# A change to a kernel

A Trainium2 kernel in raw Bass. Each change is traced through the code before it is run; then its result is given, and at the end why.

## The inputs

From the reference program:

~~~python
kernel_name = 'mk_adaln_d1_jaxref_r4_c7d84d'
~~~

The reference program's inputs, by name, type and shape:

~~~text
L0_attn_x: float32 [2, 2048, 256]
L0_attn_Wqkv: float32 [256, 256]
L0_attn_temp: float32 [16, 1]
L0_attn_Wout: float32 [256, 256]
L0_attn_bout: float32 [256]
L0_ffn_g1: float32 [256]
L0_ffn_g2: float32 [256]
L0_ffn_Wq: float32 [256, 256]
L0_ffn_Wkc: float32 [64, 256]
L0_ffn_Wvc: float32 [64, 256]
L0_ffn_Wo: float32 [256, 256]
L0_ffn_Wr: float32 [8, 256]
L0_ffn_expert_bias: float32 [8]
L0_ffn_sW1: float32 [256, 256]
L0_ffn_sW2: float32 [256, 256]
L0_ffn_sW3: float32 [256, 256]
L0_ffn_eW1: float32 [8, 256, 256]
L0_ffn_eW2: float32 [8, 256, 256]
L0_ffn_eW3: float32 [8, 256, 256]
L0_c: float32 [2, 256]
L0_wmod: float32 [256, 1536]
~~~

## The kernel

This version passes the check below. Parts that the changes do not touch are left out, as marked.

~~~python
from contextlib import ExitStack
import concourse.bass as bass
from concourse import mybir
ALU = mybir.AluOpType
ACT = mybir.ActivationFunctionType
F32 = mybir.dt.float32
F32R = mybir.dt.float32r
AX = mybir.AxisListType.X
P = 128
D = 256
NB = 2
NT = 16
S = 2048
# ... lines 14 to 19 stand in the diff
        self.nc, self.ctx = nc, ctx
        self.q = {k: [] for k in ("pe", "act", "dve", "pool", "sp")}
        self.sem = {k: ctx.enter_context(nc.semaphore("s_" + k)) for k in ("pe", "act", "dve", "pool")}
        self.n = {k: 0 for k in self.sem}
        self.dsem = 0
    def put(self, k, fn, waits):
        self.n[k] += 1
        self.q[k].append((flat(waits), fn, self.sem[k], 1))
        return (self.sem[k], self.n[k])
    def T(self, fn, *w):
        return self.put("pe", fn, w)
    def A(self, fn, *w):
        return self.put("act", fn, w)
    def V(self, fn, *w):
        return self.put("dve", fn, w)
    def G(self, fn, *w):
        return self.put("pool", fn, w)
    def counter(self):
        self.dsem += 1
        return [self.ctx.enter_context(self.nc.semaphore(f"d{self.dsem}")), 0]
    def dma(self, k, out, in_, *w, on=None):
        return self.start(k, lambda e: e.dma_start(out, in_), w, on)
    def start(self, k, fn, w, on=None):
        on = on or self.counter()
        on[1] += 1
        self.q[k].append((flat(w), fn, on[0], 16))
        return (on[0], 16 * on[1])
    def do(self, k, fn, *w):
        self.q[k].append((flat(w), fn, None, 0))
    def wait(self, k, *w):
        self.q[k].append((flat(w), None, None, 0))
    def play(self, k, eng):
        seen = {}
        for waits, fn, sem, inc in self.q[k]:
# ... lines 54 to 57 left out
            if fn is not None:
                ins = fn(eng)
                if sem is not None:
                    ins.then_inc(sem, inc)
# ... lines 62 to 71 left out
def bc(ap, n, axis):
    return ap.unsqueeze(axis).to_broadcast(list(ap.shape[:axis]) + [n] + list(ap.shape[axis:]))
# ... lines 74 to 76 left out
def _build(nc, ctx, I, out):
    pr = Prog(nc, ctx)
    T, A, V, G, dma = pr.T, pr.A, pr.V, pr.G, pr.dma
    def sb(name, shape, dt=F32, c=None):
        return (c or ctx).enter_context(nc.sbuf_tensor(name, shape, dt))
    PS = ctx.enter_context(nc.psum_tensor("PS", [P, 8, 512], F32))
    rel = {i: [] for i in range(8)}
    class Ring:
        def __init__(self, banks):
            self.banks, self.i = banks, 0
        def take(self):
            b = self.banks[self.i % len(self.banks)]
            self.i += 1
            return b
    ident = sb("ident", [P, P])
    X2 = sb("X2", [P, NB * NT, D])
    gb = sb("gb", [P, NB, D])
# ... lines 94 to 96 left out
    ssq2 = sb("ssq2", [P, NB * NT])
    rs2 = sb("rs2", [P, NB * NT])
    x1d = nc.dram_tensor("x1_scratch", [NB, S, D], F32, kind="Internal").ap()
    tri = sb("tri", [P, 2, P])
    ebB = sb("ebB", [P, NE])
    pri = sb("pri", [P, NE])
    thr = sb("thr", [1, NTI])
    wr = sb("wr", [P, 2, NE])
# ... lines 105 to 112 stand in the diff
    r_v = sb("r_v", [1, NTI])
    rm = sb("rm", [P, 8, NT])
    oh1 = sb("oh1", [P, NT, NE])
    oh2 = sb("oh2", [P, NT, NE])
    gate = sb("gate", [P, NB, 2, NT])
    slot = sb("slot", [P, NB, 2, NT], mybir.dt.int32)
# ... lines 119 to 125 stand in the diff
    t_tri = dma("act", tri[:, :, :], I["tri"])
    t_thr = dma("act", thr[:, :], I["thr"])
    t_wr0 = dma("act", wr[:, :, :], I["wrT"].rearrange("(c p) n -> p c n", p=P))
    t_eb = dma("act", ebB[:, :], I["ebias"].unsqueeze(0).to_broadcast([P, NE]))
    t_pri = dma("act", pri[:, :], I["pri"].unsqueeze(0).to_broadcast([P, NE]))
    t_g1 = dma("act", g1c[:, :], I["g1"])
    t_g2 = dma("act", g2c[:, :], I["g2"])
    t_e0 = V(lambda e: e.memset(eps[:, 0:1], EPS_LN))
# ... lines 134 to 140 stand in the diff
    cX = ExitStack()
    x = sb("x", [P, NB * NT, D], c=cX)
    rows = sb("rows", [P, NB, 4, D], c=cX)
    st = sb("st", [P, 4, 6], c=cX)
    mv = sb("mv", [P, NB * NT, 2], c=cX)
    sd = sb("sd", [P, NB * NT], c=cX)
    rs = sb("rs", [P, NB * NT], c=cX)
    xn = sb("xn", [P, 2, 4, D], c=cX)
# ... lines 149 to 153 left out
    gab = sb("gab", [P, NB, D], c=c1)
    boutB = sb("boutB", [P, D], c=c1)
    gtmp = sb("gtmp", [P, 2, D], c=c1)
    wqkv = sb("wqkv", [P, 2, D], c=c1)
    wout = sb("wout", [P, 2, D], c=c1)
    wouts = sb("wouts", [P, 2, NB, D], c=c1)
    mask = sb("mask", [P, 2, 16], c=c1)
    tempB = sb("tempB", [P, 16], c=c1)
    LB = sb("LB", [P, 2, NB, 16], c=c1)
# ... lines 163 to 194 left out
    def mod_cols(e):
        for i in range(2):
            for j in range(2):
                for k in range(2):
                    mm = e.matmul(PS[:, 0, (i * 2 + j) * 2:(i * 2 + j) * 2 + 2],
# ... lines 200 to 206 left out
    rel[0] = [t_modc]
    t_rows = []
    for b in range(NB):
        def mod_rows(e, b=b):
            for n in range(2):
                for k in range(2):
                    mm = e.matmul(PS[:, 2 + 2 * b + n, :], silB[:, k, b, :],
# ... lines 214 to 225 left out
        V(lambda e, b=b, pg=pg: e.tensor_copy(rows[:, b, 1, :], pg[:, 1, :]), t_mr)
# ... lines 227 to 232 left out
    ring = Ring([0, 1, 2, 3, 4, 5, 6, 7])
    def layernorm(g, src, tsrc, twrite):
        ts = slice(4 * g, 4 * g + 4)
        for i in range(4):
            ta = V(lambda e, i=i: e.bn_stats(st[:, i, :], src[:, 4 * g + i, :]), tsrc, ln_done[-1:])
# ... lines 238 to 251 left out
    for g in range(8):
# ... lines 253 to 255 left out
        for dc in range(2):
# ... lines 257 to 268 left out
        cols = slice(g * 512, g * 512 + 512)
        for oc in range(2):
            k = ring.take()
            def proj(e, oc=oc, k=k):
                for dc in range(2):
                    mm = e.matmul(PS[:, k, :], wqkv[:, dc, oc * P:oc * P + P], hT[:, dc, :], start=(dc == 0), stop=(dc == 1))
                return mm
            tm = T(proj, t_h, t_wq, rel[k])
            ta = A(lambda e, oc=oc, k=k, b=b, g=g, cols=cols: e.activation(
# ... lines 278 to 291 left out
    for b in range(NB):
# ... lines 293 to 300 left out
        def logits(e, b=b, pl=pl):
            for i in range(NT):
                for oc in range(2):
                    mm = e.matmul(pl[:, i, :], w2T[:, oc, b * S + i * P:b * S + i * P + P], LB[:, oc, b, :],
                                  start=(oc == 0), stop=(oc == 1))
            return mm
        tl = T(logits, t_lb, rel[k])
        t = V(lambda e, b=b, pl=pl: e.tensor_reduce(lm[:, b, :, 0], pl, AX, ALU.max), tl)
        t = V(lambda e, b=b, pl=pl: e.tensor_tensor(lg[:, :, :], pl, bc(lm[:, b, :, 0], 16, 2), ALU.subtract), t, lg_free)
        rel[k] = [t]
# ... lines 311 to 316 left out
        for g in range(4):
            cols = slice(b * S + g * 512, b * S + g * 512 + 512)
# ... lines 319 to 321 left out
            for oc in range(2):
                k = ring.take()
                def tr(e, oc=oc, k=k):
                    for i in range(4):
                        mm = e.transpose(PS[:, k, i * P:i * P + P], piE[:, i, oc * P:oc * P + P], ident[:, :])
# ... lines 327 to 353 left out
        for i in range(NT // 2):
            k = ring.take()
            def oproj(e, b=b, i=i, k=k):
                for j in range(2):
                    n = b * S + (2 * i + j) * P
                    for oc in range(2):
                        mm = e.matmul(PS[:, k, j * D:j * D + D], wT[:, oc, n:n + P], wouts[:, oc, b, :],
                                      start=(oc == 0), stop=(oc == 1))
                return mm
            t = T(oproj, t_wg, t_d, rel[k])
            n = b * NT + 2 * i
            t = V(lambda e, n=n, k=k: e.tensor_tensor(x[:, n:n + 2, :], PS[:, k, :].rearrange("p (t d) -> p t d", d=D),
                                                      x[:, n:n + 2, :], ALU.add), t, t_xp[b])
            rel[k] = [t]
            t_x1.append(t)
    t_p1 = [t_x1[-1], t_piT[1], t_pe, t]
    c1.close()
    t_sp = [dma("sp", tokens(x1d, b), x[:, b * NT:b * NT + NT, :], t_x1[8 * b + 7]) for b in range(NB)]
    t_h2 = []
    sq_prev = None
    for g in range(8):
        b = g // 4
        ts = slice(4 * g, 4 * g + 4)
        t_xn = layernorm(g, x, t_x1[2 * g + 1], xn_free[g % 2])
        t = V(lambda e, g=g, b=b: e.tensor_tensor(xn[:, g % 2, :, :], xn[:, g % 2, :, :], bc(rows[:, b, 2, :], 4, 1),
                                                  ALU.mult), t_xn)
        t = V(lambda e, g=g, b=b, ts=ts: e.tensor_tensor(X2[:, ts, :], xn[:, g % 2, :, :], bc(rows[:, b, 1, :], 4, 1),
                                                         ALU.add), t)
        for i in range(4):
            n = 4 * g + i
            sq = A(lambda e, g=g, i=i, n=n: e.activation(xn[:, g % 2, i, :], X2[:, n, :], ACT.Square,
                                                         accum_out=ssq2[:, n:n + 1]), t)
        xn_free[g % 2] = sq
        t = A(lambda e, ts=ts: e.activation(rs2[:, ts], ssq2[:, ts], ACT.Sqrt, bias=eps[:, 1:2], scale=1.0 / D), sq)
        t_h2.append(V(lambda e, ts=ts: e.reciprocal(rs2[:, ts], rs2[:, ts]), t))
    t_p2 = [t_h2[-1], sq, t_sp]
# ... lines 390 to 424 stand in the diff
        def job(i):
            n = b * NT + i
            s = cnt[0] % 2
            cnt[0] += 1
            k = ring.take()
            t = V(lambda e: e.tensor_scalar(nx[:, s, :], X2[:, n, :], rs2[:, n:n + 1], None, ALU.mult),
                  t_h2[n // 4], st_nx[s], t_p1, t_p2)
            def tr(e):
                for dc in range(2):
                    mm = e.transpose(PS[:, k, dc * P:dc * P + P], nx[:, s, dc * P:dc * P + P], ident[:, :])
                return mm
            t = T(tr, t, rel[k])
            st_nx[s] = t
            for dc in range(2):
                t2 = A(lambda e, dc=dc: e.activation(nxT[:, dc, i * P:i * P + P], PS[:, k, dc * P:dc * P + P], ACT.Copy,
                                                     scale=g1c[:, dc:dc + 1]), t, t_g1, nxT_free[b])
            rel[k] = [t2]
            t_nxT[b, i] = t2
        return [lambda i=i: job(i) for i in range(NT)]
    def k_jobs(b):
        def job(c):
            k = ring.take()
            def mmk(e):
                for dc in range(2):
                    mm = e.matmul(PS[:, k, :], wk[:, dc, :], nxT[:, dc, c * 512:c * 512 + 512], start=(dc == 0), stop=(dc == 1))
                return mm
            t = T(mmk, t_wk, t_nxT[b, 4 * c + 3], rel[k])
            cols = slice(c * 512, c * 512 + 512)
            ta = A(lambda e: e.activation(KA[0:64, b, cols], PS[0:64, k, :], ACT.Copy), t, t_p1, t_p2)
            ta = A(lambda e: e.activation(KB[0:64, b, cols], PS[0:64, k, :], ACT.Copy), t)
            th = V(lambda e: e.tensor_copy(ktm[64:128, :].bitcast(F32R), PS[64:128, k, :]), ta, ktm_free[0], t_p1, t_p2)
            tv = V(lambda e: e.tensor_tensor(KA[64:128, b, cols], PS[64:128, k, :], ktm[64:128, :], ALU.subtract), th)
            ktm_free[0] = tv
            rel[k] = [tv]
            t_k[b, c] = tv
        return [lambda c=c: job(c) for c in range(4)]
    def v_jobs(b):
        def job(c):
            k = ring.take()
            def mmv(e):
                for i in range(4):
                    for dc in range(2):
                        mm = e.matmul(PS[:, k, i * 64:i * 64 + 64], nxT[:, dc, (4 * c + i) * P:(4 * c + i + 1) * P],
                                      wv[:, dc, :], start=(dc == 0), stop=(dc == 1))
# ... lines 469 to 476 stand in the diff
    def q_jobs(b, pair):
        def job(c):
            k = ring.take()
            def mmq(e):
                for dc in range(2):
                    mm = e.matmul(PS[:, k, :], wqp[:, dc, pair * P:pair * P + P], nxT[:, dc, c * 512:c * 512 + 512],
                                  start=(dc == 0), stop=(dc == 1))
                return mm
            t = T(mmq, t_wqp, t_nxT[b, 4 * c + 3], rel[k])
# ... lines 486 to 524 stand in the diff
    t_X2 = {}
    def proj_jobs(bh):
        b, h = bh // 4, bh % 4
        def job(i):
            k = ring.take()
            s = i % 2
            n = b * NT + i
            t = T(lambda e: e.matmul(PS[:, k, 0:257], O[0:65, i * P:i * P + P], woa[0:65, h, :], start=True, stop=True),
                  t_O[bh, i // 8], t_woa, rel[k])
            O_free[i // 8] = [t]
            t = V(lambda e: e.reciprocal(rz[:, s, :], PS[:, k, 256:257]), t, rz_free[s], t_p1, t_p2)
            t = V(lambda e: e.scalar_tensor_tensor(X2[:, n, :], PS[:, k, 0:256], rz[:, s, :], X2[:, n, :],
                                                   ALU.mult, ALU.add), t, t_X2.get(n))
            rz_free[s] = t
            t_X2[n] = t
# ... lines 540 to 551 stand in the diff
            bk = SB[gs % 2]
# ... lines 553 to 602 stand in the diff
    t_gate = {}
    r_free = [None]
    sqt = [None]
    xT_free = [None, None]
    def b8(ap):
        return bc(ap, NE, 2)
    def norm_jobs(b):
        def job(i):
            n = b * NT + i
            s = cnt[0] % 2
            cnt[0] += 1
            sqt[0] = A(lambda e: e.activation(nx[:, s, :], X2[:, n, :], ACT.Square, accum_out=ssq2[:, n:n + 1]),
                       t_X2[n], st_nx[s], sqt[0])
            st_nx[s] = sqt[0]
        def close():
            ts = slice(b * NT, b * NT + NT)
            t = A(lambda e: e.activation(rs2[:, ts], ssq2[:, ts], ACT.Sqrt, bias=eps[:, 1:2], scale=1.0 / D), sqt[0],
                  (pr.sem["dve"], pr.n["dve"]))
# ... lines 621 to 627 stand in the diff
            k = ring.take()
            t = V(lambda e: e.tensor_scalar(nx[:, s, :], X2[:, n, :], rs2[:, n:n + 1], None, ALU.mult), t_rs[b], st_nx[s])
            def tr(e):
                for dc in range(2):
                    mm = e.transpose(PS[:, k, dc * P:dc * P + P], nx[:, s, dc * P:dc * P + P], ident[:, :])
                return mm
# ... lines 634 to 649 stand in the diff
        t = A(lambda e: e.activation(r_q[:, :, :], r_l[:, :, :], ACT.Exp), t)
        t = V(lambda e: e.tensor_reduce(rm[:, 1, :], r_q[:, :, :], AX, ALU.add), t)
        t = V(lambda e: e.reciprocal(rm[:, 1, :], rm[:, 1, :]), t)
        t = V(lambda e: e.tensor_tensor(r_q[:, :, :], r_q[:, :, :], b8(rm[:, 1, :]), ALU.mult), t)
        for r, (oh, col) in enumerate(((oh1, 2), (oh2, 3))):
            t = V(lambda e, col=col: e.tensor_reduce(rm[:, col, :], r_q[:, :, :], AX, ALU.max), t)
            t = V(lambda e, oh=oh, col=col: e.tensor_tensor(oh[:, :, :], r_q[:, :, :], b8(rm[:, col, :]), ALU.is_equal), t)
            t = V(lambda e, oh=oh: e.tensor_tensor(oh[:, :, :], oh[:, :, :], bc(pri[:, :], NT, 1), ALU.mult), t, t_pri)
            t = V(lambda e, oh=oh: e.tensor_reduce(rm[:, 4, :], oh[:, :, :], AX, ALU.max), t)
            t = V(lambda e, oh=oh: e.tensor_tensor(oh[:, :, :], oh[:, :, :], b8(rm[:, 4, :]), ALU.is_equal), t)
            if r == 0:
                t = V(lambda e: e.scalar_tensor_tensor(r_q[:, :, :], oh1[:, :, :], -4.0, r_q[:, :, :], ALU.mult, ALU.add), t)
        tm = V(lambda e: e.tensor_tensor(r_M[:, :, :], oh1[:, :, :].rearrange("p t e -> p e t"),
                                         oh2[:, :, :].rearrange("p t e -> p e t"), ALU.add), t)
        k = ring.take()
# ... lines 665 to 668 left out
        tc = T(count, tm, t_tri, rel[k])
        t = V(lambda e: e.tensor_tensor(rm[:, 5, :], rm[:, 3, :], rm[:, 2, :], ALU.subtract), t)
        t = A(lambda e: e.activation(rm[:, 5, :], rm[:, 5, :], ACT.Exp), t)
# ... lines 672 to 685 left out
        rel[k] = [t1]
# ... lines 687 to 695 left out
        for j, oh in enumerate((oh1, oh2)):
            t2 = V(lambda e, oh=oh: e.tensor_tensor(r_M[:, :, :], oh[:, :, :].rearrange("p t e -> p e t"), r_c[:, :, :],
                                                    ALU.mult), t, tc)
            t2 = V(lambda e, j=j: e.tensor_reduce(rm[:, 7, :], r_M[:, :, :].rearrange("p e t -> p t e"), AX, ALU.add), t2)
            t = V(lambda e, j=j: e.tensor_copy(slot[:, b, j, :], rm[:, 7, :]), t2)
        t_slot[b] = t
        t = V(lambda e: e.tensor_tensor(r_t[:, :, :], bc(r_e[0:1, 2, :], NTI, 1), bc(thr[:, :], NE, 2), ALU.is_le), te, t_thr)
        t = V(lambda e: e.tensor_reduce(r_v[:, :], r_t[:, :, :], AX, ALU.add), t)
        t_texp[b] = V(lambda e: e.tensor_scalar(texp[:, b, :], r_v[:, :], float(NE - 1), None, ALU.min), t)
        r_free[0] = t_texp[b]
    t_slot, t_texp = {}, {}
    c_sc = [pr.counter() for _ in range(NB)]
    def scatter_jobs(b):
        def job(i):
            n = b * NT + i
            s = cnt[0] % 2
            cnt[0] += 1
            t = V(lambda e: e.tensor_scalar(nx[:, s, :], X2[:, n, :], rs2[:, n:n + 1], None, ALU.mult), t_rs[b], st_nx[s])
            for j in range(2):
                on = c_nx[s]
                t2 = pr.start("pool", lambda e, j=j: e.indirect_dma_start(
                    out=xbuf[b], out_offset=bass.IndirectOffsetOnAxis(ap=slot[:, b, j, i:i + 1], axis=0),
                    in_=nx[:, s, :], in_offset=None), [t, t_slot[b], t_zf], on)
            st_nx[s] = t2
            t_nxs[n] = t
            t_sc[b] = [(c[0], 16 * c[1]) for c in c_nx]
# ... lines 722 to 749 stand in the diff
    t_p3 = [t_main, t_X2[31], (pr.sem["pe"], pr.n["pe"]), (pr.sem["act"], pr.n["act"]), (pr.sem["dve"], pr.n["dve"])]
    c3.close()
    c4 = ExitStack()
    wst = sb("wst", [P, 2, 2, 768], c=c4)
    wh = sb("wh", [P, NE + 1, 2, 768], F32R, c=c4)
# ... lines 755 to 760 stand in the diff
    xhf = xh[:, :, :, :].bitcast(F32)
    sg = sb("sg", [P, 2, D], c=c4)
    hg = sb("hg", [P, 2, D], c=c4)
    hh = sb("hh", [P, 3, 2, P], F32R, c=c4)
# ... lines 765 to 772 stand in the diff
    for j, ex in enumerate([NE] + list(range(NE))):
        s = j % 2
        t = dma("sp", wst[:, s, :, :], wd[ex], t_p3, t_wsp.get(j - 2), on=c_w[s])
        ws = []
        for dc in range(2):
            t1 = A(lambda e, ex=ex, s=s, dc=dc: e.activation(wh[:, ex, dc, 0:512], wst[:, s, dc, 0:512], ACT.Copy,
                                                             scale=g2c[:, dc:dc + 1]), t, t_p3)
            ws.append(V(lambda e, ex=ex, s=s, dc=dc: e.scalar_tensor_tensor(
                wl[:, ex, dc, 0:512], wst[:, s, dc, 0:512], g2c[:, dc:dc + 1], whf[:, ex, dc, 0:512],
                ALU.mult, ALU.subtract), t, t1))
        t1 = A(lambda e, ex=ex, s=s: e.activation(wh[:, ex, :, 512:768], wst[:, s, :, 512:768], ACT.Copy), t, t_p3)
        ws.append(V(lambda e, ex=ex, s=s: e.tensor_tensor(wl[:, ex, :, 512:768], wst[:, s, :, 512:768],
                                                          whf[:, ex, :, 512:768], ALU.subtract), t, t1))
        t_wsp[j] = ws
    t_wall = [t_wsp[j] for j in range(9)]
# ... lines 788 to 795 stand in the diff
    d_xg, d_x, d_hg, d_h = {}, {}, {}, {}
    t_ys = {}
    t_yo = {0: [], 1: []}
    regs = {}
    def expert(s, e):
        return NE if tiles[s][0] is None else regs[s]
    def fetch(s):
        g, i = tiles[s]
        q = s % NX
        if g is None:
            d_xg[s] = V(lambda e: e.tensor_scalar(xg[:, q, :], X2[:, i, :], rs2[:, i:i + 1], None, ALU.mult),
                        t_rs[i // NT], f_xg[q], t_p3)
        else:
            d_xg[s] = dma("sp", xg[:, q, :], xbuf[g][i * P:i * P + P, :], t_sc[g], t_zf, f_xg[q], t_p3, on=c_x[q])
    def split_x(s):
        q, r = s % NX, s % 3
        k = tring.take()
        def tr(e):
            for dc in range(2):
                mm = e.transpose(PS[:, k, dc * P:dc * P + P], xg[:, q, dc * P:dc * P + P], ident[:, :])
            return mm
        t = T(tr, d_xg[s], rel[k])
        f_xg[q] = t
        pv = PS[:, k, 0:256].rearrange("p (c n) -> p c n", c=2)
        ta = A(lambda e: e.activation(xh[:, r, :, :], pv, ACT.Copy), t, f_x[r])
        tv = V(lambda e: e.tensor_tensor(xl[:, r, :, :], pv, xhf[:, r, :, :], ALU.subtract), ta, f_x[r])
        rel[k] = [tv]
        d_x[s] = tv
    def up(s):
# ... lines 825 to 831 left out
        def f(e):
            ex = expert(s, e)
            n = 0
            for dc in range(2):
                for w, a in ((wh, xh), (wh, xl), (wl, xh)):
                    mm = e.matmul(PS[:, k, :], a[:, r, dc, :], wsel(w, ex, dc, 0, 512), start=(n == 0), stop=(n == 5))
# ... lines 838 to 841 left out
        ta = A(lambda e: e.activation(sg[:, q, :], PS[:, k, 0:256], ACT.Silu), t, f_sg[q])
        tv = V(lambda e: e.tensor_tensor(hg[:, q, :], PS[:, k, 256:512], sg[:, q, :], ALU.mult), ta, f_hg[q])
        f_sg[q] = tv
        rel[k] = [tv]
# ... lines 846 to 850 left out
    def split_h(s):
        q, r = s % 2, s % 3
        k = tring.take()
        def tr(e):
            for dc in range(2):
                mm = e.transpose(PS[:, k, dc * P:dc * P + P], hg[:, q, dc * P:dc * P + P], ident[:, :])
            return mm
        t = T(tr, d_hg[s], rel[k])
        f_hg[q] = t
        pv = PS[:, k, 0:256].rearrange("p (c n) -> p c n", c=2)
        ta = A(lambda e: e.activation(hh[:, r, :, :], pv, ACT.Copy), t, f_h[r])
        tv = V(lambda e: e.tensor_tensor(hl[:, r, :, :], pv, hhf[:, r, :, :], ALU.subtract), ta, f_h[r])
        rel[k] = [tv]
        d_h[s] = tv
    def down(s):
        g, i = tiles[s]
        r = s % 3
        k = yring.take()
        def f(e):
            ex = expert(s, e)
            n = 0
            for fc in range(2):
                for a, w in ((hh, wh), (hh, wl), (hl, wh)):
                    mm = e.matmul(PS[:, k, 0:256], a[:, r, fc, :], wsel(w, ex, fc, 512, 768), start=(n == 0), stop=(n == 5))
                    n += 1
            return mm
        t = T(f, d_h[s], rel[k])
        f_h[r] = t
        if g is None:
            t = V(lambda e: e.tensor_tensor(X2[:, i, :], PS[:, k, 0:256], X2[:, i, :], ALU.add), t, t_nxs[i], d_xg[s])
            t_X2[i] = t
        else:
            t = A(lambda e: e.activation(yo[:, r, :], PS[:, k, 0:256], ACT.Copy), t, f_yo[r])
# ... lines 884 to 924 stand in the diff
            if s == at:
                todo.append((n, make()))
        if s == -2:
            for q in range(2):
                fetch(q)
        if 0 <= s + 4 < NTL and s + 4 >= 2:
            fetch(s + 4)
# ... lines 932 to 935 left out
        if 0 <= s < NTL:
            split_h(s)
        for n, jobs in todo:
            for _ in range(min(n, len(jobs))):
                jobs.pop(0)()
        if 0 <= s - 1 < NTL:
            down(s - 1)
    for n, jobs in todo:
        while jobs:
            jobs.pop(0)()
    pr.wait("sp", t_fin)
    c4.close()
    block = ctx.enter_context(nc.Block())
    @block.sync
    def _(eng):
        pr.play("sp", eng)
    @block.scalar
    def _(eng):
        pr.play("act", eng)
    @block.vector
    def _(eng):
        pr.play("dve", eng)
    @block.gpsimd
    def _(eng):
        pr.play("pool", eng)
    @block.tensor
    def _(eng):
        pr.play("pe", eng)
def kernel(**inputs):
# ... lines 965 to 970 left out
    mask = np.zeros((D, 16), np.float32)
    mask[np.arange(D), np.arange(D) // 16] = 1.0
    woa = np.zeros((65, 4, 257), np.float32)
    woa[0:64, :, 0:256] = tr(a["L0_ffn_Wo"]).reshape(4, 64, D).transpose(1, 0, 2)
# ... lines 975 to 992 left out
    I, feeds = {}, {}
    for n, v in arrays.items():
        v = np.ascontiguousarray(v)
        feeds["in_" + n] = v
        I[n] = nc.dram_tensor("in_" + n, v.shape, mybir.dt.from_np(v.dtype), kind="ExternalInput").ap()
# ... lines 998 to 1001 left out
~~~

## The check

Each version is built for the chip and then run in the instruction-level simulator with its race detector on. The run must end, and the outputs must be finite and agree with the reference within bounds. A version can fail by a data race, a semaphore race, a deadlock, NaN or inf, wrong values, a read of memory that it has not written, or a refusal by the build. The simulator fills memory that was never written with NaN and refuses most reads of bytes that still belong to an earlier tile.

## Change 1, to the kernel above

~~~diff
--- before.py
+++ after.py
@@ -14,6 +14,8 @@
 NE = 8
 EPS_LN = 1e-5
 EPS_RMS = 1e-6
+SIDE = 3
+POOL_EVERY = 4
 NTI = 39
 class Prog:
     def __init__(self, nc, ctx):
@@ -105,8 +107,8 @@
     r_l = sb("r_l", [P, NT, NE])
     r_q = sb("r_q", [P, NT, NE])
     r_M = sb("r_M", [P, NE, NT])
-    r_s = sb("r_s", [P, NE, NT])
-    r_c = sb("r_c", [P, NE, NT])
+    r_s = r_l[:, :, :].rearrange("p t e -> p (t e)").rearrange("p (e t) -> p e t", e=NE)
+    r_c = r_q[:, :, :].rearrange("p t e -> p (t e)").rearrange("p (e t) -> p e t", e=NE)
     r_e = sb("r_e", [P, 6, NE])
     r_i = sb("r_i", [P, NE], mybir.dt.int32)
     r_t = sb("r_t", [1, NTI, NE])
@@ -119,7 +121,7 @@
     texp = sb("texp", [1, NB, NTI], mybir.dt.int32)
     nx = sb("nx", [P, 2, D])
     xT = sb("xT", [P, 2, 2, P])
-    zero = sb("zero", [P, 2, D])
+    zero = sb("zero", [P, D])
     xbuf = [nc.dram_tensor(f"xbuf{b}", [NTI * P, D], F32, kind="Internal").ap() for b in range(NB)]
     ybuf = [nc.dram_tensor(f"ybuf{b}", [NTI * P, D], F32, kind="Internal").ap() for b in range(NB)]
     t_id = dma("sp", ident[:, :], I["ident"])
@@ -134,7 +136,7 @@
     t_eps = V(lambda e: e.memset(eps[:, 1:2], EPS_RMS))
     for dc in range(2):
         t_wr = V(lambda e, dc=dc: e.tensor_scalar(wr[:, dc, :], wr[:, dc, :], g2c[:, dc:dc + 1], None, ALU.mult), t_wr0, t_g2)
-    t_z = G(lambda e: e.memset(zero[:, :, :], 0.0))
+    t_z = G(lambda e: e.memset(zero[:, :], 0.0))
     def tokens(ap, b):
         return ap[b].rearrange("(p t) d -> p t d", t=NT)
     c1 = ExitStack()
@@ -390,35 +392,39 @@
     cX.close()
     c3 = ExitStack()
     nxT = sb("nxT", [P, 2, S], c=c3)
-    QA = sb("QA", [P, 4, S], F32R, c=c3)
-    QB = sb("QB", [P, 4, S], F32R, c=c3)
+    QA = sb("QA", [P, 3, S], F32R, c=c3)
+    QB = sb("QB", [P, 3, S], F32R, c=c3)
     KA = sb("KA", [P, NB, S], F32R, c=c3)
     KB = sb("KB", [P, NB, S], F32R, c=c3)
-    ktm = sb("ktm", [P, 512], c=c3)
-    VA = sb("VA", [P, NB * NT, 65], c=c3)
-    PT = sb("PT", [P, 4, 1024], c=c3)
+    ktm = xT[:, :, :, :].rearrange("p a c n -> p (a c n)")
+    VH = sb("VH", [P, NB * NT, 65], F32R, c=c3)
+    VL = sb("VL", [P, NB * NT, 65], F32R, c=c3)
+    PT = sb("PT", [P, 2, 1024], c=c3)
+    PH = sb("PH", [P, 3, 1024], F32R, c=c3)
+    PL = sb("PL", [P, 3, 1024], F32R, c=c3)
     O = sb("O", [65, S], c=c3)
-    mx = sb("mx", [P, 2, NT, 4], c=c3)
-    m16 = sb("m16", [P, 2, NT], c=c3)
-    mT = sb("mT", [NT, 2, P], F32R, c=c3)
+    mx = sb("mx", [P, 2, 8, 4], c=c3)
+    m16 = sb("m16", [P, 2, 8], c=c3)
+    mT = sb("mT", [8, 2, P], F32R, c=c3)
     rz = sb("rz", [P, 2, 1], c=c3)
     wk = sb("wk", [P, 2, P], c=c3)
     wv = sb("wv", [P, 2, 64], c=c3)
     wqp = sb("wqp", [P, 2, D], c=c3)
     woa = sb("woa", [65, 4, 257], c=c3)
     ktf, qaf = ktm, QA[:, :, :].bitcast(F32)
-    kaf = KA[:, :, :].bitcast(F32)
+    vhf, phf = VH[:, :, :].bitcast(F32), PH[:, :, :].bitcast(F32)
     t_wk = dma("sp", wk[:, :, :], I["wkcT2"].rearrange("(c p) n -> p c n", p=P), t_p1, t_p2)
     t_wv = dma("sp", wv[:, :, :], I["wvcT"].rearrange("(c p) n -> p c n", p=P), t_p1, t_p2)
     t_wqp = dma("sp", wqp[:, :, :], I["wqT"].rearrange("(c p) n -> p c n", p=P), t_p1, t_p2)
     t_woa = dma("sp", woa[:, :, :], I["woA"], t_p1, t_p2)
     t = G(lambda e: e.memset(KB[64:65, :, :].bitcast(F32), -1.0), t_p1, t_p2)
-    t_one = G(lambda e: e.memset(VA[:, :, 64:65], 1.0), t)
+    t = G(lambda e: e.memset(VH[:, :, 64:65].bitcast(F32), 1.0), t)
+    t_one = G(lambda e: e.memset(VL[:, :, 64:65].bitcast(F32), 0.0), t)
     st_nx = [None, None]
     t_nxT = {}
     nxT_free = {0: [t_p1, t_p2], 1: []}
     t_k, t_v, t_q = {}, {}, {}
-    q_free = {0: [], 1: []}
+    q_free = [[], [], []]
     ktm_free = [None]
     cnt = [0]
     def nx_jobs(b):
@@ -469,8 +475,9 @@
                 return mm
             t = T(mmv, t_wv, t_nxT[b, 4 * c + 3], rel[k])
             n = b * NT + 4 * c
-            t = A(lambda e: e.activation(VA[:, n:n + 4, 0:64], PS[:, k, 0:256].rearrange("p (t d) -> p t d", d=64),
-                                         ACT.Copy), t, t_one)
+            pv = PS[:, k, 0:256].rearrange("p (t d) -> p t d", d=64)
+            t = A(lambda e: e.activation(VH[:, n:n + 4, 0:64], pv, ACT.Copy), t, t_one)
+            t = V(lambda e: e.tensor_tensor(VL[:, n:n + 4, 0:64], pv, vhf[:, n:n + 4, 0:64], ALU.subtract), t)
             rel[k] = [t]
             t_v[b, c] = t
         return [lambda c=c: job(c) for c in range(4)]
@@ -486,39 +493,43 @@
             t_last_q[b] = t
             cols = slice(c * 512, c * 512 + 512)
             for j in range(2):
-                s, r = 2 * pair + j, slice(64 * j, 64 * j + 64)
-                ta = A(lambda e, s=s, r=r: e.activation(QA[0:64, s, cols], PS[r, k, :], ACT.Copy), t, q_free[pair], t_p1, t_p2)
+                s, r = (4 * b + 2 * pair + j) % 3, slice(64 * j, 64 * j + 64)
+                ta = A(lambda e, s=s, r=r: e.activation(QA[0:64, s, cols], PS[r, k, :], ACT.Copy), t, q_free[s], t_p1, t_p2)
                 ta = A(lambda e, s=s, r=r: e.activation(QA[64:128, s, cols], PS[r, k, :], ACT.Copy), t)
                 tv = V(lambda e, s=s, r=r: e.tensor_tensor(QB[0:64, s, cols], PS[r, k, :], qaf[r, s, cols], ALU.subtract),
-                       ta, q_free[pair])
+                       ta, q_free[s])
                 t_q[b, 2 * pair + j, c] = tv
                 t = tv if j == 0 else t
             rel[k] = [tv]
         return [lambda c=c: job(c) for c in range(4)]
     t_last_q = {}
+    MJ = {}
     mx_free = [None, None]
     m_free = [None, None]
     t_m = {}
-    def max_jobs(bh):
-        b, h = bh // 4, bh % 4
-        s = bh % 2
+    def max_jobs(bh, half):
+        b, h, qs = bh // 4, bh % 4, bh % 3
+        s = (2 * bh + half) % 2
+        last = []
         def job(i, c):
             k = ring.take()
-            t = T(lambda e: e.matmul(PS[:, k, :], QA[:, h, i * P:i * P + P], KA[:, b, c * 512:c * 512 + 512],
+            t = T(lambda e: e.matmul(PS[:, k, :], QA[:, qs, i * P:i * P + P], KA[:, b, c * 512:c * 512 + 512],
                                      start=True, stop=True), t_q[b, h, i // 4], t_k[b, c], rel[k])
-            t = V(lambda e: e.tensor_reduce(mx[:, s, i, c:c + 1], PS[:, k, :], AX, ALU.max), t, mx_free[s], t_p1, t_p2)
+            t = V(lambda e: e.tensor_reduce(mx[:, s, i % 8, c:c + 1], PS[:, k, :], AX, ALU.max), t, mx_free[s], t_p1, t_p2)
             rel[k] = [t]
-        def close():
-            k = ring.take()
-            t = V(lambda e: e.tensor_reduce(m16[:, s, :], mx[:, s, :, :], AX, ALU.max), rel[ring.banks[0]],
-                  rel[ring.banks[1 % len(ring.banks)]], [rel[x] for x in ring.banks], m_free[s])
-            mx_free[s] = t
-            t = T(lambda e: e.transpose(PS[0:NT, k, 0:P], m16[:, s, :], ident[:, :]), t, rel[k])
-            t = V(lambda e: e.tensor_copy(mT[:, s, :], PS[0:NT, k, 0:P]), t, m_free[s], t_p1, t_p2)
+            last[:] = [t]
+        def close1():
+            mx_free[s] = V(lambda e: e.tensor_reduce(m16[:, s, :], mx[:, s, :, :], AX, ALU.max), last, m_free[s])
+        def close2():
+            k = ring.take()
+            t = T(lambda e: e.transpose(PS[0:8, k, 0:P], m16[:, s, :], ident[:, :]), mx_free[s], rel[k])
+            t = V(lambda e: e.tensor_copy(mT[:, s, :], PS[0:8, k, 0:P]), t, m_free[s], t_p1, t_p2)
             rel[k] = [t]
-            t_m[bh] = dma("sp", QB[64:65, h, :].bitcast(F32), mT[:, s, :].bitcast(F32), t, q_free[h // 2])
-            m_free[s] = t_m[bh]
-        return [lambda i=i, c=c: job(i, c) for i in range(NT) for c in range(4)] + [close]
+            t_m[bh, half] = dma("sp", QB[64:65, qs, half * 1024:half * 1024 + 1024].bitcast(F32),
+                                mT[:, s, :].bitcast(F32), t, q_free[qs])
+            m_free[s] = t_m[bh, half]
+        jobs = [lambda i=i, c=c: job(i, c) for i in range(8 * half, 8 * half + 8) for c in range(4)]
+        return jobs + [close1, close2]
     O_free = [t_p1 + t_p2, []]
     t_O = {}
     rz_free = [None, None]
@@ -540,12 +551,19 @@
             rel[k] = [t]
         return [lambda i=i: job(i) for i in range(NT)]
     SB = [(0, 1), (2, 3)]
-    pt_free = [None] * 4
+    pt_free, ph_free, pl_free = [None] * 2, [None] * 3, [None] * 3
     step = [0]
     def main(bh, jobs):
-        b, h = bh // 4, bh % 4
+        b, h, qs = bh // 4, bh % 4, bh % 3
         nstep = 32
         state = {}
+        done, slots = [0], [0]
+        def side():
+            slots[0] += 1
+            upto = min(len(jobs), -(-len(jobs) * slots[0] // (SIDE * (nstep - 2))))
+            while done[0] < upto:
+                jobs[done[0]]()
+                done[0] += 1
         def qk(i):
             qc, kc = divmod(i, 16)
             gs = step[0] + i
@@ -553,50 +571,60 @@
             def f(e):
                 for n in range(2):
                     q0 = qc * 1024 + n * 512
-                    e.matmul(PS[:, bk[n], :], KA[:, b, kc * P:kc * P + P], QA[:, h, q0:q0 + 512], start=True, stop=False)
+                    e.matmul(PS[:, bk[n], :], KA[:, b, kc * P:kc * P + P], QA[:, qs, q0:q0 + 512], start=True, stop=False)
                 for n in range(2):
                     q0 = qc * 1024 + n * 512
-                    mm = e.matmul(PS[:, bk[n], :], KB[0:65, b, kc * P:kc * P + P], QB[0:65, h, q0:q0 + 512],
+                    mm = e.matmul(PS[:, bk[n], :], KB[0:65, b, kc * P:kc * P + P], QB[0:65, qs, q0:q0 + 512],
                                   start=False, stop=True)
                 return mm
-            t = T(f, t_m[bh], [t_q[b, h, c] for c in range(4)], t_k[b, kc // 4], t_one, rel[bk[0]], rel[bk[1]])
-            ps = gs % 4
-            t = A(lambda e: e.activation(PT[:, ps, :], PS[:, bk[0]:bk[0] + 2, :].rearrange("p a n -> p (a n)"), ACT.Exp,
-                                         scale=0.125), t, pt_free[ps], t_p1, t_p2)
+            t = T(f, t_m[bh, qc], [t_q[b, h, 2 * qc + c] for c in range(2)], t_k[b, kc // 4], t_one, rel[bk[0]], rel[bk[1]])
+            p, r = gs % 2, gs % 3
+            t = A(lambda e: e.activation(PT[:, p, :], PS[:, bk[0]:bk[0] + 2, :].rearrange("p a n -> p (a n)"), ACT.Exp,
+                                         scale=0.125), t, pt_free[p], t_p1, t_p2)
             rel[bk[0]], rel[bk[1]] = [t], [t]
-            state[i] = (t, ps)
-        def av(i):
+            th = A(lambda e: e.activation(PH[:, r, :], PT[:, p, :], ACT.Copy), t, ph_free[r], t_p1, t_p2)
+            sub = G if gs % POOL_EVERY == POOL_EVERY - 1 else V
+            tl = sub(lambda e: e.tensor_tensor(PL[:, r, :], PT[:, p, :], phf[:, r, :], ALU.subtract), th, t, pl_free[r],
+                     t_p1, t_p2)
+            pt_free[p] = tl
+            state[i] = (th, tl, r)
+        def av(i, n):
             qc, kc = divmod(i, 16)
-            t, ps = state[i]
+            th, tl, r = state[i]
+            c = slice(n * 512, n * 512 + 512)
             def f(e):
-                for n in range(2):
-                    mm = e.matmul(PS[0:65, 4 + n, :], VA[:, b * NT + kc, :], PT[:, ps, n * 512:n * 512 + 512],
-                                  start=(kc == 0), stop=(kc == 15))
-                return mm
-            t = T(f, t, t_v[b, kc // 4], rel[4] if kc == 0 else None, rel[5] if kc == 0 else None)
-            pt_free[ps] = t
+                e.matmul(PS[0:65, 4 + n, :], VH[:, b * NT + kc, :], PH[:, r, c], start=(kc == 0), stop=False)
+                e.matmul(PS[0:65, 4 + n, :], VL[:, b * NT + kc, :], PH[:, r, c], start=False, stop=False)
+                return e.matmul(PS[0:65, 4 + n, :], VH[:, b * NT + kc, :], PL[:, r, c], start=False, stop=(kc == 15))
+            t = T(f, th, tl, t_v[b, kc // 4], rel[4 + n] if kc == 0 else None)
+            ph_free[r] = pl_free[r] = t
             if kc == 15:
-                t = A(lambda e: e.activation(O[:, qc * 1024:qc * 1024 + 1024],
-                                             PS[0:65, 4:6, :].rearrange("p a n -> p (a n)"), ACT.Copy), t, O_free[qc])
+                q0 = qc * 1024 + n * 512
+                t = A(lambda e: e.activation(O[:, q0:q0 + 512], PS[0:65, 4 + n, :], ACT.Copy), t, O_free[qc])
                 t_O[bh, qc] = t
-                rel[4], rel[5] = [t], [t]
-            return t
-        per = -(-len(jobs) // (nstep - 3)) if jobs else 0
+                rel[4 + n] = [t]
         qk(0)
         for i in range(nstep):
             if i + 1 < nstep:
                 qk(i + 1)
-            for j in jobs[i * per:(i + 1) * per]:
-                j()
-            tl = av(i)
-        q_done = pr.n["pe"]
+            side()
+            if i >= 1:
+                av(i - 1, 0)
+                side()
+                av(i - 1, 1)
+            side()
+        av(nstep - 1, 0)
+        av(nstep - 1, 1)
+        while done[0] < len(jobs):
+            jobs[done[0]]()
+            done[0] += 1
         step[0] += nstep
-        return (pr.sem["pe"], q_done)
+        return (pr.sem["pe"], pr.n["pe"])
     c_z = pr.counter()
     for b in range(NB):
         zv = xbuf[b].rearrange("(n p a) d -> n p a d", p=P, a=3)
         for n in range(NTI // 3):
-            t_zf = dma("sp", zv[n], bc(zero[:, 0, :], 3, 1), t_z, t_p2, on=c_z)
+            t_zf = dma("sp", zv[n], bc(zero[:, :], 3, 1), t_z, t_p2, on=c_z)
     t_rs = {}
     t_rl = {}
     t_sc = {}
@@ -621,7 +649,8 @@
             t_rs[b] = V(lambda e: e.reciprocal(rs2[:, ts], rs2[:, ts]), t)
         return [lambda i=i: job(i) for i in range(NT)] + [close]
     def rlog_jobs(b):
-        def job(i):
+        held = {}
+        def first(i):
             n = b * NT + i
             s = cnt[0] % 2
             cnt[0] += 1
@@ -634,16 +663,27 @@
             t = T(tr, t, rel[k])
             st_nx[s] = t
             t = A(lambda e: e.activation(xT[:, s, :, :], PS[:, k, 0:256].rearrange("p (c n) -> p c n", c=2), ACT.Copy),
-                  t, xT_free[s])
+                  t, xT_free[s], ktm_free[0])
+            rel[k] = [t]
+            held[i] = (s, t)
+        def second(i):
+            s, t = held[i]
+            k = ring.take()
             def mm(e):
                 for dc in range(2):
-                    m = e.matmul(PS[:, k, 256:256 + NE], xT[:, s, dc, :], wr[:, dc, :], start=(dc == 0), stop=(dc == 1))
+                    m = e.matmul(PS[:, k, 0:NE], xT[:, s, dc, :], wr[:, dc, :], start=(dc == 0), stop=(dc == 1))
                 return m
-            t = T(mm, t, t_wr)
+            t = T(mm, t, t_wr, rel[k])
             xT_free[s] = t
-            t_rl[b] = V(lambda e: e.tensor_tensor(r_l[:, i, :], PS[:, k, 256:256 + NE], ebB[:, :], ALU.add), t, t_eb, r_free[0])
+            t_rl[b] = V(lambda e: e.tensor_tensor(r_l[:, i, :], PS[:, k, 0:NE], ebB[:, :], ALU.add), t, t_eb, r_free[0])
             rel[k] = [t_rl[b]]
-        return [lambda i=i: job(i) for i in range(NT)]
+        out = []
+        for i in range(NT + 1):
+            if i < NT:
+                out.append(lambda i=i: first(i))
+            if i >= 1:
+                out.append(lambda i=i: second(i - 1))
+        return out
     def route(b):
         t = V(lambda e: e.tensor_reduce(rm[:, 0, :], r_l[:, :, :], AX, ALU.max), t_rl[b])
         t = V(lambda e: e.tensor_tensor(r_l[:, :, :], r_l[:, :, :], b8(rm[:, 0, :]), ALU.subtract), t)
@@ -722,28 +762,30 @@
         return [lambda i=i: job(i) for i in range(NT)]
     t_nxs = {}
     c_nx = [pr.counter(), pr.counter()]
-    for j in nx_jobs(0) + k_jobs(0) + v_jobs(0) + q_jobs(0, 0) + max_jobs(0):
+    for j in nx_jobs(0) + k_jobs(0) + v_jobs(0) + q_jobs(0, 0) + max_jobs(0, 0):
         j()
     ring = Ring([6, 7])
     for bh in range(8):
         b, h = bh // 4, bh % 4
-        jobs = proj_jobs(bh - 1) if bh else []
-        if h == 0:
-            jobs = q_jobs(b, 1) + jobs
-        if b == 0 and h == 1:
+        jobs = max_jobs(0, 1) if bh == 0 else []
+        if h % 2:
+            nb, npair = (b, 1) if h == 1 else (b + 1, 0)
+            if nb < NB:
+                jobs = jobs + [lambda j=j, nb=nb, npair=npair: q_jobs(nb, npair)[j]() for j in range(4)]
+        jobs = jobs + (proj_jobs(bh - 1) if bh else [])
+        if bh == 2:
             nxT_free[1] = [t_last_q[0]]
-            jobs = jobs + nx_jobs(1)
-        if b == 0 and h == 2:
-            jobs = jobs + k_jobs(1) + v_jobs(1) + q_jobs(1, 0)
+            jobs = jobs + nx_jobs(1) + [lambda j=j: k_jobs(1)[j]() for j in range(4)] + [lambda j=j: v_jobs(1)[j]() for j in range(4)]
         if bh == 5:
             jobs = jobs + norm_jobs(0) + rlog_jobs(0)
         if bh == 6:
             jobs = jobs + [lambda: route(0)] + scatter_jobs(0)
         if bh < 7:
-            jobs = jobs + max_jobs(bh + 1)
+            jobs = jobs + [lambda j=j, hf=hf, bh=bh: MJ[bh + 1, hf][j]() for hf in range(2) for j in range(34)]
+            for hf in range(2):
+                MJ[bh + 1, hf] = max_jobs(bh + 1, hf)
         t_main = main(bh, jobs)
-        if h % 2:
-            q_free[h // 2] = [t_main]
+        q_free[bh % 3] = [t_main]
     ring = Ring([6, 7, 0, 1, 2, 3, 4, 5])
     for j in proj_jobs(7):
         j()
@@ -755,6 +797,7 @@
     wl = sb("wl", [P, NE + 1, 2, 768], F32R, c=c4)
     whf = wh[:, :, :, :].bitcast(F32)
     NX = 4
+    NG = 4
     xg = sb("xg", [P, NX, D], c=c4)
     xh = sb("xh", [P, 3, 2, P], F32R, c=c4)
     xl = sb("xl", [P, 3, 2, P], F32R, c=c4)
@@ -765,8 +808,8 @@
     hl = sb("hl", [P, 3, 2, P], F32R, c=c4)
     hhf = hh[:, :, :, :].bitcast(F32)
     yo = sb("yo", [P, 3, D], c=c4)
-    y12 = sb("y12", [P, 2, 2, D], c=c4)
-    xo = sb("xo", [P, 2, D], c=c4)
+    y12 = sb("y12", [P, NG, 2, D], c=c4)
+    xo = sb("xo", [P, NG, D], c=c4)
     t_wsp = {}
     wd = I["wexp"].rearrange("e (c p) n -> e p c n", p=P)
     c_w = [pr.counter(), pr.counter()]
@@ -788,8 +831,8 @@
     tiles = ([(None, i) for i in range(NT)] + [(0, i) for i in range(NTI)] + [(1, i) for i in range(NTI)]
              + [(None, NT + i) for i in range(NT)])
     NTL = len(tiles)
-    tring, hring, yring = Ring([0, 1, 2]), Ring([3, 4]), Ring([5, 6])
-    ring = Ring([7])
+    tring, hring, yring = Ring([0, 1]), Ring([3, 4]), Ring([5, 6])
+    ring = Ring([2, 7])
     c_x = [pr.counter() for _ in range(NX)]
     c_y = [pr.counter() for _ in range(3)]
     f_xg, f_x, f_sg, f_hg, f_h, f_yo = [t_p3] * NX, [t_p3] * 3, [t_p3] * 2, [t_p3] * 2, [t_p3] * 3, [t_p3] * 3
@@ -884,41 +927,42 @@
             f_yo[r] = dma("act", ybuf[g][i * P:i * P + P, :], yo[:, r, :], t, on=c_y[r])
             t_yo[g] = [f_yo[x] for x in range(3)]
         rel[k] = [t]
-    c_g = [pr.counter(), pr.counter()]
-    c_xo = [pr.counter(), pr.counter()]
-    f_g, f_xo = [t_p3, t_p3], [t_p3, t_p3]
+    c_g = [pr.counter() for _ in range(NG)]
+    c_xo = [pr.counter() for _ in range(NG)]
+    f_g, f_xo = [t_p3] * NG, [t_p3] * NG
+    d_xo = {}
     t_fin = []
     c_out = pr.counter()
     d_g = {}
     def gather(n):
-        b, i, s = n // NT, n % NT, n % 2
+        b, i, s = n // NT, n % NT, n % NG
+        d_xo[n] = dma("sp", xo[:, s, :], tokens(x1d, b)[:, i, :], f_xo[s], t_sp, on=c_xo[s])
         for j in range(2):
             d_g[n] = pr.start("pool", lambda e, j=j: e.indirect_dma_start(
                 out=y12[:, s, j, :], out_offset=None, in_=ybuf[b],
                 in_offset=bass.IndirectOffsetOnAxis(ap=slot[:, b, j, i:i + 1], axis=0)),
                 [t_yo[b], f_g[s], t_slot[b]], c_g[s])
     def finish(n):
-        b, i, s = n // NT, n % NT, n % 2
-        tl = dma("sp", xo[:, s, :], tokens(x1d, b)[:, i, :], f_xo[s], t_sp, on=c_xo[s])
+        b, i, s = n // NT, n % NT, n % NG
         t = V(lambda e: e.scalar_tensor_tensor(X2[:, n, :], y12[:, s, 0, :], gate[:, b, 0, i:i + 1], X2[:, n, :],
                                                ALU.mult, ALU.add), d_g[n], t_gate[b], t_X2[n])
         t = V(lambda e: e.scalar_tensor_tensor(X2[:, n, :], y12[:, s, 1, :], gate[:, b, 1, i:i + 1], X2[:, n, :],
                                                ALU.mult, ALU.add), t)
         f_g[s] = t
         t = V(lambda e: e.tensor_tensor(X2[:, n, :], X2[:, n, :], gb[:, b, :], ALU.mult), t)
-        t = V(lambda e: e.tensor_tensor(X2[:, n, :], X2[:, n, :], xo[:, s, :], ALU.add), t, tl)
+        t = V(lambda e: e.tensor_tensor(X2[:, n, :], X2[:, n, :], xo[:, s, :], ALU.add), t, d_xo[n])
         f_xo[s] = t
         t_fin.append(dma("sp", tokens(out, b)[:, i, :], X2[:, n, :], t, on=c_out))
     def combine_jobs(b):
         def job(i):
             if i < NT:
                 gather(b * NT + i)
-            if i >= 1:
-                finish(b * NT + i - 1)
-        return [lambda i=i: job(i) for i in range(NT + 1)]
+            if i >= NG - 1:
+                finish(b * NT + i - NG + 1)
+        return [lambda i=i: job(i) for i in range(NT + NG - 1)]
     side = [(0, 3, lambda: norm_jobs(1) + rlog_jobs(1) + [lambda: route(1)] + scatter_jobs(1)),
             (NT + NTI + 3, 1, lambda: combine_jobs(0)),
-            (NT + 2 * NTI + 3, 1, lambda: combine_jobs(1))]
+            (NT + 2 * NTI + 3, 2, lambda: combine_jobs(1))]
     todo = []
     for s in range(-2, NTL + 2):
         for at, n, make in side:
~~~

### Trace

1. Hunks in order.
   - Constants SIDE and POOL_EVERY.
   - r_s and r_c become views of r_l and r_q. zero shrinks to [P, D].
   - c3: QA/QB get 3 slots, ktm becomes a view of xT, VH/VL replace VA, PT has 2 slots, PH/PL have 3, mx/m16/mT cover half the q tiles.
   - v_jobs writes VH, then VL. q_jobs picks its slot mod 3. max_jobs is split by half, with close1 and close2.
   - main: side() pacing, PH/PL, av per bank 4 + n.
   - Zero fill uses the smaller tile. rlog_jobs is split into first and second. The head loop reorders its jobs.
   - Expert phase: tring [0,1], ring [2,7], NG = 4 slots of y12/xo, finish lagging gather by 3, combine_jobs(1) at 2 jobs per step.

2. Space in c3, in bytes: nxT 16384, QA+QB 49152, KA+KB 32768, VH+VL 16640, PT 8192, PH+PL 24576, O 8192, mx/m16/mT/rz 1352, wk/wv/wqp/woa 7696. The sum is 164952. The printed outer tensors are X2 32768, ident 512, gb 2048, ssq2/rs2 256, tri 1024, ebB/pri 64, thr 156, wr 64, r_l/r_q/r_M 1536, r_e 192, r_i 32, r_t 1248, r_v 156, rm 512, oh1/oh2 1024, gate/slot 512, texp 312, nx/xT 4096, zero 1024: 47536. The total is 212488 against about 212992 usable (SBUF page of the Trainium skill: about 208 KiB). Lines 94 to 96 are left out; g1c, g2c and eps, used as columns, need few bytes. It fits narrowly on the printed lines. c4 sums to 158720, which leaves room.

3. Do the aliased names collide? route(0) reads r_l last in the Exp on ACT, before the count stage, and reads r_q last in the is_equal chain. The next r_l write waits `r_free[0]` = t_texp. The lines that write r_s and r_c are left out; the printed order shows no overlap. ktm is used by k_jobs(0) and k_jobs(1), the latter at bh 2. xT is first written at bh 5 and waits `ktm_free[0]`. Closed.

4. Slots of QA/QB: head bh uses bh % 3. At bh 1, q_jobs(0,1) writes slots 2 and 0, and slot 0 waits t_main(0). At bh 3, heads 4 and 5 go to slots 1 and 2, waiting t_main(1) and t_main(2). At bh 5, heads 6 and 7 go to slots 0 and 1, waiting t_main(3) and t_main(4). The running head's slot is never among them.

5. Is `t_m[0, 1]` present when qk(16) is emitted at i = 15? There are 34 + 68 = 102 jobs, and 2 + 14*3 = 44 side calls have been made, so upto = ceil(102*44/90) = 50, past the 34 needed. It exists. In max_jobs, s equals half; the m16 write waits the DMA in m_free, and mT [8,128] fills 1024 columns. `last` holds the final DVE tick when close1 flattens it.

6. PT/PH/PL: qk(i+1) writes PH slot (gs+1) % 3, where gs = step[0] + i, last read by av(i-2), both halves of which were emitted in the previous trip. PT slot reuse waits tl, which itself waits th. On every fourth step Pool does the subtraction; its operands are all SBUF, and the next PL writer waits `pl_free[r]`. PSUM banks 4 and 5 each hold one group, with start only at kc 0.

7. Could the O write overtake proj_jobs? av(15, 0) is emitted at i = 16 after 2 + 45 + 1 = 48 side calls. At bh 7 there are 16 jobs, so ceil(16*48/90) = 9 are done, and half 0 needs 8. At bh 1, 47 of 88 are done and 12 are needed. `O_free[0]` is the right token.

8. rlog: the order is first 0, first 1, second 0, first 2, second 1. first 2 reuses slot 0 after second 0 set `xT_free`. The bank is released by the ACT read, and second takes its own bank. This holds.

9. combine_jobs(0) starts at s = 58 with one job per step. The last down of group 0 (tile 54) is emitted at s = 55. X2 tiles 0..15 had their shared part added by s = 16. Gather slots n % 4: gather(n+4) comes after finish(n) within the jobs, since job i gathers i and finishes i - 3. Closed.

10. combine_jobs(1) starts at s = 16 + 78 + 3 = 97, now with 2 jobs per step, 19 jobs. finish(16+i) is job i + 3, so it is emitted at s = 97 + (i+3)//2. Tile (None, 16+i) has index 94 + i. Its shared expert result is added to X2 by down(s - 1), emitted at s = 95 + i, and inside one trip the todo jobs precede `down(s - 1)`. Does finish stay behind down?
   - i = 0: finish at 98, down at 95.
   - i = 4: finish at 100, down at 99.
   - i = 5: job 8 at 101, down at 100.
   - i = 6: job 9 at 101, down(100) also at 101 but after the jobs. finish(22) is emitted first.
   - i = 9: job 12 at 103, down at 104.
   - i = 15: job 18 at 106, down at 110.
   The old rate of 1, with finish lagging by one, gave finish(16+i) at 98 + i, always later than 95 + i.

11. Consequence for n = 22. finish waits `t_X2[n]`, which is still the token of proj_jobs(7), so the DVE scales and combines X2[:, 22, :] without the shared part. Then `dma("sp", tokens(out, b)[:, i, :], X2[:, n, :], t, on=c_out)` reads that tile. After it on DVE, down emits `tensor_tensor(X2[:, i, :], PS[:, k, 0:256], X2[:, i, :], ALU.add)` with waits t, `t_nxs[i]`, `d_xg[s]`. None of these is on c_out, which is waited for only by the final `pr.wait("sp", t_fin)`. d_xg[100] is the fetch at s = 96, a DVE op before the output DMA. The matmul token t comes from hh, and nothing in that chain waits for the output DMA. So a DMA read and a DVE write of the same X2 bytes are unordered.

12. The same emission order, finish ahead of down, holds for tiles 22 to 31. Their output also lacks the shared expert contribution, which would be wrong values at the comparison. The unordered pair arises during the run, ahead of the comparison, and is fixed by the emission order. Nothing earlier in the trace fails; the tight space sum is another exposure. The forecast is a data race on X2 between the output DMA and the late down, with wrong values behind it.

Verdict before the run: it fails with a data race (chance of passing: 4 in 100).

### Result

The version failed with a data race.

~~~text
RaceCondition: Single-core race (core 0)
READ(X2) without proper synchronization with prior op WRITE(X2) which is DVE instruction #2133, but this READ is only synchronized with DVE instructions through #2132.
Prior Instruction I-7782 : DVE TensorTensor wait:S[d66]>=96 out=[dt.float32@X2_set+5632:[[8192, 128], [1, 256]]] in=[dt.float32@X2_set+5632:[[8192, 128], [1, 256]], dt.float32@xo_set+512:[[1024, 128], [1, 256]]] op=AluOpType.add  update:S[s_dve]++1
Current Instruction I-7784 : DVE TensorTensor wait:S[s_pe]>=2033 out=[dt.float32@X2_set+5632:[[8192, 128], [1, 256]]] in=[dt.float32@PS_set+2560:[[4096, 128], [1, 256]], dt.float32@X2_set+5632:[[8192, 128], [1, 256]]] op=AluOpType.add  update:S[s_dve]++1
~~~

## Why change 1 failed

Another version passed the same check. Against the failing version:

~~~diff
--- before.py
+++ after.py
@@ -962,7 +962,7 @@
         return [lambda i=i: job(i) for i in range(NT + NG - 1)]
     side = [(0, 3, lambda: norm_jobs(1) + rlog_jobs(1) + [lambda: route(1)] + scatter_jobs(1)),
             (NT + NTI + 3, 1, lambda: combine_jobs(0)),
-            (NT + 2 * NTI + 3, 2, lambda: combine_jobs(1))]
+            (NT + 2 * NTI + 2, 1, lambda: combine_jobs(1))]
     todo = []
     for s in range(-2, NTL + 2):
         for at, n, make in side:
@@ -987,7 +987,7 @@
     for n, jobs in todo:
         while jobs:
             jobs.pop(0)()
-    pr.wait("sp", t_fin)
+    pr.wait("sp", t_fin[-1])
     c4.close()
     block = ctx.enter_context(nc.Block())
     @block.sync
~~~

`combine_jobs(1)` starts at s = 16 + 78 + 3 = 97 and pops 2 jobs a step. finish(16+i) is job i + 3, so it is emitted at s = 97 + (i+3)//2; the shared-expert `down(s - 1)` for the same tile comes at s = 95 + i, after the jobs of that trip. For i = 6 both fall at 101, so finish(22) goes first.

X2_set+5632 is 22 * 256. I-7782 is the last add of finish(22); its d66 >= 96 fits the sixth use of `c_xo[2]` (n = 2, 6, 10, 14, 18, 22). I-7784 is down's `X2[:, i, :]` add. It waits on PE and on older tokens (`t_nxs[i]`, `d_xg[s]`), while finish waited on the stale `t_X2[n]`. Nothing makes the read wait for DVE #2133.

The message supplies the rule: queue order on DVE does not count as synchronization for this read.

The repair's start of 96 and rate of 1 put finish(16+i) at 99 + i, behind down at 95 + i, so `t_X2[n]` carries down's token. That is a cure.

A chip would be harmed as well. The Trainium skill's VectorE page says DRAIN does not make a same-engine read-after-write safe. The output DMA can also send the tile without the shared term (not run).

The trace in hindsight. The forecast was right. Step 10 decided it: finish(22) and its down share s = 101 and finish is emitted first. The cause matches, but the reported pair does not. Step 12 is false in "a data race on X2 between the output DMA and the late down": the message names two DVE adds, I-7782 and I-7784, as a read after a write. The DMA pair of step 11 is also unordered by the printed waits, but the run did not report it.

The wrong values of tiles 22 to 31 in step 12 are absent from the passing version, as is the DMA pair, since its finish follows down. The recounts of steps 2, 5, 7 and 9 hold. Steps 2 and 3 partly rested on left-out lines. The run got through the build, which settles the tight space doubt.

To carry over. When a change alters the start, rate or lag of side jobs that update the same tile as the main loop, compute the emission step of both for a late tile. A token fetched from a table such as `t_X2` is stale if the reader is emitted before the writer, and the later DVE access then needs a wait or an explicit drain, unless the reader is moved behind the writer, as the repair does.
